# A change to a kernel

A Trainium2 kernel in raw Bass. Each change is traced through the code before it is run; then its result is given, and at the end why.

## The inputs

From the reference program:

~~~python
kernel_name = 'mk_adaln_d1_jaxref_r8_1d7159'
~~~

The reference program's inputs, by name, type and shape:

~~~text
L0_attn_x: float32 [16, 256, 128]
L0_attn_Wq: float32 [128, 128]
L0_attn_Wk: float32 [128, 128]
L0_attn_Wv: float32 [128, 128]
L0_attn_Wo: float32 [128, 128]
L0_ffn_Wqkv: float32 [6, 128, 3072]
L0_ffn_q_scale: float32 [6, 64]
L0_ffn_k_scale: float32 [6, 64]
L0_ffn_Wo: float32 [6, 1024, 128]
L0_ffn_ln_g: float32 [6, 128]
L0_ffn_ln_b: float32 [6, 128]
L0_ffn_W1: float32 [6, 128, 682]
L0_ffn_b1: float32 [6, 682]
L0_ffn_W2: float32 [6, 341, 128]
L0_ffn_b2: float32 [6, 128]
L0_c: float32 [16, 128]
L0_wmod: float32 [128, 768]
~~~

## The kernel

This version passes the check below. Parts that the changes do not touch are left out, as marked.

~~~python
from contextlib import ExitStack
import numpy as np
import concourse.bass as bass
from concourse import mybir
F32 = mybir.dt.float32
BF16 = mybir.dt.bfloat16
ACT = mybir.ActivationFunctionType
ALU = mybir.AluOpType
AX = mybir.AxisListType
P = 128
D = 128
B, S = 16, 256
TPB = S // P
NT = B * TPB
DEPTH = 6
H, DH = 16, 64
INNER = H * DH
PAIRS = H // 2
WIN = 32
WIDE = WIN + P
F = 341
FCH = [(0, 128), (128, 128), (256, 85)]
HPC = 8
CH = HPC * DH
KQ = 4
AT = NT + 1
YT = NT + 2
OT = 2 * NT + 1
FT = 4
NF = NT // FT
MASKED = -1.0e30
EPS = 1e-5
RMS_SCALE = float(D) ** -0.5
POOL_SETUP = 9
QK_SCALE = 8.0
ATT1_SCALE = float(D) ** -0.5
CR = 2
CHUNK_COL = [INNER, 0, INNER + CH, CH, 2 * INNER, 2 * INNER + CH]
def build(nc, a_x, a_wq, a_wk, a_wv, a_wo, f_wqkv, f_qs, f_ks, f_wo, f_g, f_b, f_w1, f_b1, f_w2, f_b2,
          c_in, wmod, ident_in, masks_in, center_in, rope_in, out):
    with ExitStack() as ctx:
        def sb(name, shape, dt=F32):
            return ctx.enter_context(nc.sbuf_tensor(name, shape, dt))
        def sem(name):
            return ctx.enter_context(nc.semaphore(name))
        bank = [ctx.enter_context(nc.psum_tensor(f"bank{i}", [P, 512], F32)) for i in range(8)]
# ... lines 47 to 53 left out
        neg_half = sb("neg_half", [P, HPC])
# ... lines 55 to 111 left out
        rc = sb("rc", [P, 2, CH])
        rs = sb("rs", [P, 2, CH])
        rsum = sb("rsum", [P, 2, CH])
        rot = sb("rot", [P, CH])
        n2 = sb("n2", [P, KQ, HPC])
        n2g = sb("n2g", [P, KQ, HPC])
        rn = sb("rn", [P, 2, KQ, HPC])
# ... lines 119 to 125 left out
        psm = sb("psm", [P, 2, 2])
        pinv = sb("pinv", [P, 2, 2])
# ... lines 128 to 147 left out
        xs_ready, xT_done, yT_ready = (sem(n) for n in ("xs_ready", "xT_done", "yT_ready"))
        chunk_done, sq_done, prod_done, red_done = (sem(n) for n in ("chunk_done", "sq_done", "prod_done", "red_done"))
        rsum_done, guard_done, rn_done, rot_done = (sem(n) for n in ("rsum_done", "guard_done", "rn_done", "rot_done"))
        rot_turned, t_copied, v_done = (sem(n) for n in ("rot_turned", "t_copied", "v_done"))
        ktail_done, vtail_done = sem("ktail_done"), sem("vtail_done")
        sims_done, max_done, shift_done, exp_done, inv_done, norm_done = (
            sem(n) for n in ("sims_done", "max_done", "shift_done", "exp_done", "inv_done", "norm_done"))
# ... lines 155 to 163 left out
        G = [bank[0], bank[1]]
        T = bank[2]
        SIM = [bank[3], bank[4]]
        PT = bank[5]
        O = bank[6]
        Z = bank[7]
        FH = [(bank[5], bank[6]), (bank[0], bank[1])]
        FT_B, FYC, FHT, FZ = bank[2], bank[3], bank[4], bank[7]
        N_CONST, N_ATTN, N_FFN = 12, 4, 7
        DA, AA, PA, GA = 26, 12, 7, 4
        def settle(eng):
            eng.wait_ge(pool_setup, POOL_SETUP)
# ... lines 176 to 213 left out
        def _(pool):
            for s in (xs_ready, rsum_done, guard_done, rn_done, rot_done, f_var, f_rstd, f_hm):
                pool.sem_inc(s, CR)
            nc.gpsimd.memset(neg_half[:], -0.5).then_inc(pool_setup, 1)
            nc.gpsimd.memset(eps[:], EPS).then_inc(pool_setup, 1)
            nc.gpsimd.memset(x[:, 0, :], 0.0).then_inc(pool_setup, 1)
            nc.gpsimd.memset(x[:, NT + 1:, :], 0.0).then_inc(pool_setup, 1)
            nc.gpsimd.memset(oT[:], 0.0).then_inc(pool_setup, 1)
            nc.gpsimd.memset(yTf[:, :, :, 0:1], 0.0).then_inc(pool_setup, 1)
            nc.gpsimd.memset(yT[:, :, 0:1], 0.0).then_inc(pool_setup, 1)
            pool.wait_ge(pool_setup, POOL_SETUP - 2)
            nc.gpsimd.memset(qT[0:DH, :, 1], 0.0).then_inc(pool_setup, 1)
            pool.wait_ge(pool_setup, POOL_SETUP - 1)
            nc.gpsimd.memset(qT[DH:P, :, 0], 0.0).then_inc(pool_setup, 1)
            pool.wait_ge(pool_setup, POOL_SETUP)
            with pool.Fori(0, B) as b:
                for half in range(2):
                    pool.wait_ge(m_act, b * AA + (3, AA)[half])
                    nc.gpsimd.tensor_tensor(var1[:], ssq[:], eps[:, 0:TPB], ALU.add).then_inc(m_pool, 1)
                    pool.wait_ge(m_pool, b * GA + (2 * half + 1))
                    nc.gpsimd.tensor_tensor(rstd[:], var1[:], neg_half[:, 0:TPB], ALU.pow).then_inc(m_pool, 1)
            def load_x(tile):
                nc.gpsimd.tensor_copy(xs[:], x[:, tile, :].rearrange("p a d -> p (a d)")).then_inc(xs_ready, 1)
            def rotate(a, following, par):
                for c in range(KQ):
                    n = a * KQ + c
                    slot = c % 2
                    pool.wait_ge(prod_done, n + (1 + CR))
                    if slot:
                        pool.wait_ge(rot_turned, n + (CR - 1))
                    nc.gpsimd.tensor_tensor(rsum[:, slot, :], rc[:, slot, :], rs[:, slot, :], ALU.add).then_inc(rsum_done, 1)
                    if c == 0:
                        load_x(following)
                    settle(pool)
                    pool.wait_ge(red_done, n + (1 + CR))
                    nc.gpsimd.tensor_scalar(n2g[:, c, :], n2[:, c, :], 1e-24, None, ALU.max).then_inc(guard_done, 1)
                    pool.wait_ge(guard_done, n + (1 + CR))
                    nc.gpsimd.tensor_tensor(rn[:, par, c, :], n2g[:, c, :], neg_half[:], ALU.pow).then_inc(rn_done, 1)
                    if slot == 0:
                        pool.wait_ge(rn_done, n + (1 + CR))
                        pool.wait_ge(rot_turned, n + (CR - 1))
                        nc.gpsimd.tensor_tensor(
                            rot[:].rearrange("p (h d) -> p h d", d=DH),
                            rsum[:, slot, :].rearrange("p (h d) -> p h d", d=DH),
                            rn[:, par, c, :, None].to_broadcast([P, HPC, DH]), ALU.mult).then_inc(rot_done, 1)
            with pool.Fori(0, DEPTH) as L:
                pool.wait_ge(attn_w_in, (L + 1) * (16 * N_ATTN))
                pool.wait_ge(x_full, (L + 1) * B)
                for i in range(4):
                    s = scales[:, i // 2, :].rearrange("p (x d) -> p x d", x=2)
                    if i % 2:
                        s = s[:, ::-1, :]
                    for t in range(TPB):
                        nc.gpsimd.tensor_tensor(
                            tables[:, i, t, :].rearrange("p (x d) -> p x d", x=2),
                            rope[:, i, t, :].rearrange("p (x d) -> p x d", x=2), s, ALU.mult).then_inc(tables_done, 1)
                load_x(bass.ds(1, 1))
                rotate(L * AT, bass.ds(2, 1), 0)
                with pool.Fori(0, B) as j:
                    for par in range(2):
                        rotate(L * AT + j * 2 + par + 1, bass.ds(j * 2 + par + 3, 1), 1 - par)
                def rstd_ffn(k, slot):
                    pool.wait_ge(f_ss, k * FT + (FT + CR))
                    nc.gpsimd.tensor_tensor(vaf[:], ssf[:], eps[:, 0:FT], ALU.add).then_inc(f_var, 1)
                    pool.wait_ge(f_var, k + (1 + CR))
                    nc.gpsimd.tensor_tensor(rsf[:, slot, :], vaf[:], neg_half[:, 0:FT], ALU.pow).then_inc(f_rstd, 1)
                rstd_ffn(L * (NF + 1), 0)
                with pool.Fori(0, NF // 2) as f:
                    for slot in range(2):
                        k = L * (NF + 1) + f * 2 + slot
                        m = (L * NF + f * 2 + slot) * FT
                        for i in range(FT):
                            pool.wait_ge(f_gelu, m + (i + 1 + CR))
                            pool.wait_ge(f_hT, m + (i - 1 + CR))
                            nc.gpsimd.tensor_tensor(hm[:, i % 2, :], ha[:, i % 2, :], gg[:, i % 2, :], ALU.mult).then_inc(f_hm, 1)
                            if i == 1:
                                rstd_ffn(k + 1, 1 - slot)
        @block.scalar
        def _(act):
# ... lines 293 to 318 left out
                act.wait_ge(m_dve, b * DA + 24)
                nc.scalar.activation(sqj[:, 0, :], xc[:, 0, :], ACT.Square, scale=RMS_SCALE, accum_out=ssq[:, 0:1]).then_inc(m_act, 1)
                nc.scalar.activation(sqj[:, 1, :], xc[:, 1, :], ACT.Square, scale=RMS_SCALE, accum_out=ssq[:, 1:2]).then_inc(m_act, 1)
            def exps(g, s, N, par):
                act.wait_ge(shift_done, g + (s + 1 + CR))
                act.wait_ge(pt_done, g + (s - 1 + CR))
                slot = s % 2
                for h in range(2):
                    c, col = (1 if s < 4 else 3), (2 * s + h) % HPC
                    last = nc.scalar.activation(pr[:, slot, h, 0:N], SIM[slot][:, h * N:(h + 1) * N], ACT.Exp,
                                                scale=rn[:, par, c, col:col + 1], bias=shift[:, slot, h:h + 1],
                                                accum_out=psm[:, slot, h:h + 1])
                last.then_inc(exp_done, 1)
            def pt_copy(g, s, par):
                act.wait_ge(pt_done, g + (s + 1 + CR))
                act.wait_ge(pv_done, g + (s - 1 + CR))
                n = 2 * P + (2 * WIN if par else 0)
                nc.scalar.activation(pT[:, s % 2, 0:n], PT[:, 0:n], ACT.Copy).then_inc(pt_copied, 1)
            def o_copy(pairs, u, w, half):
                act.wait_ge(pv_done, pairs + CR)
                act.wait_ge(wo_done, w + ((0 if half else 1) + CR))
                nc.scalar.activation(oT[:, 4 * half:4 * half + 4, :], O[:].rearrange("p (c t) -> p c t", c=4),
                                     ACT.Copy).then_inc(o_copied, 1)
            def y_copy(y, par):
                if par:
                    act.wait_ge(xT_done, y + (1 + CR))
                    act.wait_ge(yT_ready, y + CR)
                    nc.scalar.activation(yT[64:P, 1, 0:1], yT[64:P, 0, P:P + 1], ACT.Copy)
                else:
                    act.wait_ge(xT_done, y + (1 + CR))
                nc.scalar.activation(yT[0:64, par, 0:P], T[0:64, 0:P], ACT.Copy)
                nc.scalar.activation(yT[64:P, par, 1:P + 1], T[64:P, 0:P], ACT.Copy).then_inc(yT_ready, 1)
            def square(a, c):
                act.wait_ge(chunk_done, a * 6 + (c + 1 + CR))
                act.wait_ge(red_done, a * KQ + (c - 1 + CR))
                nc.scalar.activation(sq[:, c % 2, :], G[c % 2][:], ACT.Square).then_inc(sq_done, 1)
            def t_copy(a, c, par):
                act.wait_ge(rot_turned, a * KQ + (c + 1 + CR))
                half = slice(4 * (c // 2), 4 * (c // 2) + 4)
                src = T[:].rearrange("p (c t) -> p c t", c=4)
                if c % 2:
                    nc.scalar.activation(qT[0:DH, par, 0, half, :], src[0:DH], ACT.Copy)
                    nc.scalar.activation(qT[DH:P, par, 1, half, :], src[DH:P], ACT.Copy).then_inc(t_copied, 1)
                    return
                if par:
                    dst = kTo[:, half, WIN:WIDE]
                else:
                    dst = kTe[:, half, :]
                nc.scalar.activation(dst, src, ACT.Copy).then_inc(t_copied, 1)
            def v_copy(a, c, par):
                act.wait_ge(chunk_done, a * 6 + (KQ + c + 1 + CR))
                nc.scalar.activation(v[:, par, c * CH:(c + 1) * CH], G[c % 2][:], ACT.Copy).then_inc(v_done, 1)
            def tile(b, a, y, w, u, par, batch):
                g = b * PAIRS
                N = WIDE if par else P
                nxt = 1 - par
                exps(g, 0, N, par)
                for s in range(PAIRS):
                    if s + 1 < PAIRS:
                        exps(g, s + 1, N, par)
                    pt_copy(g, s, par)
                    if s == 0:
                        o_copy(g, u, w, 1)
                        t_copy(a - 1, 3, par)
                        square(a, 0)
                    if s == 1:
                        square(a, 1)
                    if s == 2:
                        y_copy(y + 1, par)
                    if s == 3:
                        if nxt:
                            act.wait_ge(sims_done, g + (5 + CR))
                            nc.scalar.activation(kTo[:, :, 0:WIN], kTe[:, :, P - WIN:P], ACT.Copy).then_inc(ktail_done, 1)
                        square(a, 2)
                    if s == 4:
                        square(a, 3)
                        t_copy(a, 0, nxt)
                    if s == 5:
                        o_copy(g + 4, u + 1, w, 0)
                        t_copy(a, 1, nxt)
                    if s == 6:
                        if not nxt:
                            act.wait_ge(vtail_done, batch * 16 + 16)
                        v_copy(a, 0, nxt)
                    if s == 7:
                        t_copy(a, 2, nxt)
                v_copy(a, 1, nxt)
            with act.Fori(0, DEPTH) as L:
                y_copy(L * YT, 0)
                for c in range(KQ):
# ... lines 409 to 412 left out
                    t_copy(L * AT, c, 0)
                y_copy(L * YT + 1, 1)
                t_copy(L * AT, 2, 0)
                with act.Fori(0, B) as j:
                    for par in range(2):
                        t = j * 2 + par
                        tile(L * NT + t, L * AT + t + 1, L * YT + t + 1, L * (NT + 1) + t, L * OT + t * 2, par, L * B + j)
                t_copy(L * AT + NT, 3, 0)
                o_copy((L + 1) * (NT * PAIRS), (L + 1) * OT - 1, L * (NT + 1) + NT, 1)
                act.wait_ge(w1c_mm, L + (1 + CR))
                nc.scalar.activation(w1c[:, 0:F], bank[0][:, 0:F], ACT.Copy)
                nc.scalar.activation(w1c[:, F:2 * F], bank[1][:, 0:F], ACT.Copy).then_inc(w1c_done, 1)
                def front(k, slot):
                    act.wait_ge(f_xT, k + (1 + CR))
                    turned = FT_B[:].rearrange("p (b t) -> p b t", b=FT // TPB)
                    nc.scalar.activation(yTf[0:64, slot, :, 0:S], turned[0:64], ACT.Copy)
                    nc.scalar.activation(yTf[64:P, slot, :, 1:S + 1], turned[64:P], ACT.Copy).then_inc(f_yT, 1)
                def squares(k):
                    act.wait_ge(f_yc, k + (1 + CR))
                    for i in range(FT):
                        nc.scalar.activation(sqf[:, i, :], FYC[:, i * P:(i + 1) * P], ACT.Square, scale=RMS_SCALE,
                                             accum_out=ssf[:, i:i + 1]).then_inc(f_ss, 1)
# ... lines 435 to 453 left out
        def _(dve):
# ... lines 455 to 470 left out
            with dve.Fori(0, B) as b:
# ... lines 472 to 474 left out
                def centred(first, src):
                    nc.vector.tensor_reduce(tsum[:], src, AX.X, ALU.add).then_inc(m_dve, 1)
                    dve.wait_ge(m_dve, at + first)
                    nc.vector.tensor_scalar(nmean[:], tsum[:], -1.0 / D, None, ALU.mult).then_inc(m_dve, 1)
                    dve.wait_ge(m_dve, at + (first + 1))
                    nc.vector.tensor_tensor(xc[:], src, nmean[:, :, None].to_broadcast([P, TPB, D]),
                                            ALU.add).then_inc(m_dve, 1)
# ... lines 482 to 505 left out
                nc.vector.tensor_reduce(nm1[:, 1:2], bank[6][:, P:P + S], AX.X, ALU.max, negate=True).then_inc(m_dve, 1)
                dve.wait_ge(m_dve, at + 15)
                nc.vector.tensor_scalar(nms1[:], nm1[:], ATT1_SCALE, None, ALU.mult).then_inc(m_dve, 1)
                dve.wait_ge(m_act, b * AA + 8)
                nc.vector.reciprocal(rin1[:], sum1[:]).then_inc(m_dve, 1)
                dve.wait_ge(m_dve, at + 17)
                nc.vector.tensor_scalar(p1[:, 0:P], p1[:, 0:P], rin1[:, 0:1], None, ALU.mult).then_inc(m_dve, 1)
                nc.vector.tensor_scalar(p1[:, P:P + S], p1[:, P:P + S], rin1[:, 1:2], None, ALU.mult).then_inc(m_dve, 1)
                dve.wait_ge(m_pe, b * PA + 7)
                nc.vector.tensor_tensor(att1[:], bank[1][:, 0:S].rearrange("p (t d) -> p t d", t=TPB),
                                        ga[:, None, :].to_broadcast([P, TPB, D]), ALU.mult).then_inc(m_dve, 1)
                dve.wait_ge(m_dve, at + 20)
                nc.vector.tensor_tensor(xn[:], x1[:, tiles, :], att1[:], ALU.add).then_inc(m_dve, 1)
                dve.wait_ge(m_dve, at + 21)
                centred(22, xn[:])
                nc.vector.tensor_copy(x1[:, tiles, :], xn[:])
                dve.wait_ge(m_pool, b * GA + 4)
                for t in range(TPB):
                    nc.vector.scalar_tensor_tensor(out=h1[:, t, :], in0=xc[:, t, :], scalar=rstd[:, t:t + 1], in1=mod[:, 4, :],
                                                   op0=ALU.mult, op1=ALU.mult).then_inc(m_dve, 1)
                dve.wait_ge(m_dve, at + 26)
                nc.vector.tensor_tensor(x[:, stream, :], h1[:], mod[:, 3:4, :].to_broadcast([P, TPB, D]), ALU.add).then_inc(x_full, 1)
            def products(a, c, par):
                dve.wait_ge(sq_done, a * KQ + (c + 1 + CR))
                dve.wait_ge(rsum_done, a * KQ + (c - 1 + CR))
                slot, which = c % 2, 2 * (c % 2)
                nc.vector.tensor_tensor(rc[:, slot, :].rearrange("p (h d) -> p h d", d=DH),
                                        G[slot][:].rearrange("p (h d) -> p h d", d=DH),
                                        tables[:, which, par:par + 1, :].to_broadcast([P, HPC, DH]), ALU.mult)
                nc.vector.tensor_tensor(
                    rs[:, slot, :].rearrange("p (h x d) -> p h x d", x=2, d=DH // 2),
                    G[slot][:].rearrange("p (h x d) -> p h x d", x=2, d=DH // 2)[:, :, ::-1, :],
                    tables[:, which + 1, par:par + 1, :].to_broadcast([P, HPC, DH]).rearrange("p h (x d) -> p h x d", x=2),
                    ALU.mult).then_inc(prod_done, 1)
            def norms(a, c):
                dve.wait_ge(sq_done, a * KQ + (c + 1 + CR))
                nc.vector.tensor_reduce(n2[:, c, :], sq[:, c % 2, :].rearrange("p (h d) -> p h d", d=DH), AX.X,
                                        ALU.add).then_inc(red_done, 1)
            def maxima(g, s, N):
                dve.wait_ge(sims_done, g + (s + 1 + CR))
                nc.vector.tensor_reduce(nmax[:, s % 2, :], SIM[s % 2][:, 0:2 * N].rearrange("p (h n) -> p h n", h=2), AX.X,
                                        ALU.max, negate=True).then_inc(max_done, 1)
            def shifts(g, a, s, par):
                dve.wait_ge(max_done, g + (s + 1 + CR))
                if s % 4 == 0:
                    dve.wait_ge(rn_done, a * KQ + ((4 if s else 2) + CR))
                c, col = (1 if s < 4 else 3), (2 * s) % HPC
                nc.vector.tensor_tensor(shift[:, s % 2, :], nmax[:, s % 2, :], rn[:, par, c, col:col + 2],
                                        ALU.mult).then_inc(shift_done, 1)
            def normalise(g, s, N):
                slot = s % 2
                dve.wait_ge(exp_done, g + (s + 1 + CR))
                nc.vector.reciprocal(pinv[:, slot, :], psm[:, slot, :]).then_inc(inv_done, 1)
                dve.wait_ge(inv_done, g + (s + 1 + CR))
                for h in range(2):
                    last = nc.vector.tensor_scalar(pr[:, slot, h, 0:N], pr[:, slot, h, 0:N], pinv[:, slot, h:h + 1], None, ALU.mult)
                last.then_inc(norm_done, 1)
            def update(w, at):
                dve.wait_ge(wo_done, w + (1 + CR))
                xt = x[:, at, :].rearrange("p a d -> p (a d)")
                nc.vector.tensor_tensor(xt, Z[:, 0:D], xt, ALU.add).then_inc(x_upd, 1)
            def tile(b, a, w, par, at):
                g = b * PAIRS
                N = WIDE if par else P
                nxt = 1 - par
                for s in range(2):
                    maxima(g, s, N)
                    shifts(g, a - 1, s, par)
                normalise(g, 0, N)
                chunk_of = {1: 0, 2: 1, 4: 2, 5: 3}
                for s in range(PAIRS):
                    if s + 2 < PAIRS:
                        maxima(g, s + 2, N)
                    if s in chunk_of:
                        products(a, chunk_of[s], nxt)
                    if s + 2 < PAIRS:
                        shifts(g, a - 1, s + 2, par)
                    if s + 1 < PAIRS:
                        normalise(g, s + 1, N)
                    if s in chunk_of:
                        norms(a, chunk_of[s])
                    if s == 3:
                        update(w, at)
            with dve.Fori(0, DEPTH) as L:
                dve.wait_ge(tables_done, L * 8 + 8)
                for c in range(KQ):
                    products(L * AT, c, 0)
                    norms(L * AT, c)
                with dve.Fori(0, B) as j:
                    for par in range(2):
                        t = j * 2 + par
                        tile(L * NT + t, L * AT + t + 1, L * (NT + 1) + t, par, bass.ds(t, 1))
                update(L * (NT + 1) + NT, bass.ds(NT, 1))
                dve.wait_ge(ffn_w_in, (L + 1) * (16 * N_FFN))
                nc.vector.tensor_scalar(w1g[:], w1[:], lng[:, 0:1], None, ALU.mult)
                nc.vector.tensor_copy(lnb_l[:], lnb[:, 0:1].to_broadcast([P, P])).then_inc(w1g_done, 1)
                dve.wait_ge(x_upd, (L + 1) * (NT + 1) + CR)
                dve.wait_ge(bias_mm, L + (1 + CR))
                nc.vector.tensor_tensor(bias1[:, 0:F], bank[5][:, 0:F], b1r[:, 0:F], ALU.add)
                nc.vector.tensor_tensor(bias1[:, F:2 * F], bank[6][:, 0:F], b1r[:, F:2 * F], ALU.add).then_inc(bias_done, 1)
                def front(k, slot, at):
                    nc.vector.tensor_tensor(xbf[:, slot], x[:, at, :], b2r[:, None, :].to_broadcast([P, FT, D]), ALU.add)
                    nc.vector.tensor_copy(xsf[:], x[:, at, :]).then_inc(f_xs, 1)
                front(L * (NF + 1), 0, bass.ds(1, FT))
                with dve.Fori(0, NF // 2) as f:
# ... lines 611 to 640 left out
        def _(pe):
# ... lines 642 to 682 left out
            def x_turn(y):
                pe.wait_ge(xs_ready, y + (1 + CR))
                nc.tensor.transpose(T[:, 0:P], xs[:], ident[:]).then_inc(xT_done, 1)
            def chunk(a, y, c, par):
                if c == 0:
                    pe.wait_ge(yT_ready, y + (1 + CR))
                if c < 2:
                    pe.wait_ge(v_done, a * 2 + (c - 1 + CR))
                else:
                    pe.wait_ge(prod_done, a * KQ + (c - 1 + CR))
                mm(G[c % 2][:], yT[:, par, 0:P], wqkv[:, CHUNK_COL[c]:CHUNK_COL[c] + CH],
                   start=True, stop=True).then_inc(chunk_done, 1)
            def turn(a, c):
                if c % 2:
                    pe.wait_ge(rsum_done, a * KQ + (c + 1 + CR))
                    src = rsum[:, 1, :]
                else:
                    pe.wait_ge(rot_done, a * 2 + (c // 2 + 1 + CR))
                    src = rot[:]
                for i in range(4):
                    last = nc.tensor.transpose(T[:, i * P:(i + 1) * P], src[:, i * P:(i + 1) * P], ident[:])
                last.then_inc(rot_turned, 1)
            def sims(g, a, s, par, batch):
                if s == 0:
                    pe.wait_ge(t_copied, a * KQ + (2 + CR))
                    if par:
                        pe.wait_ge(ktail_done, batch + (1 + CR))
                if s == 4:
                    pe.wait_ge(t_copied, a * KQ + (4 + CR))
                pe.wait_ge(exp_done, g + (s - 1 + CR))
                N = WIDE if par else P
                kT, mask = (kTo, mask_odd) if par else (kTe, mask_even)
                bk = SIM[s % 2]
                mm(bk[:, 0:2 * N].rearrange("p (h n) -> p h n", h=2), identb[:], mask[:, None, :].to_broadcast([P, 2, N]),
                   start=True, stop=False, skip_group_check=True)
                for h in range(2):
                    last = mm(bk[:, h * N:(h + 1) * N], qT[:, par, h, s, :], kT[:, s, :], start=False, stop=(h == 1),
                              skip_group_check=True)
                last.then_inc(sims_done, 1)
            def p_turn(g, s, par):
                pe.wait_ge(norm_done, g + (s + 1 + CR))
                pe.wait_ge(pt_copied, g + (s + CR))
                slot = s % 2
                own = WIN if par else 0
                for h in range(2):
                    last = nc.tensor.transpose(PT[:, h * P:(h + 1) * P], pr[:, slot, h, own:own + P], ident[:])
                if par:
                    for h in range(2):
                        last = nc.tensor.transpose(PT[0:WIN, 2 * P + h * WIN:2 * P + (h + 1) * WIN], pr[0:WIN, slot, h, 0:WIN],
                                                   ident[0:WIN, 0:WIN])
                last.then_inc(pt_done, 1)
            def outputs(g, a, u, s, par, batch):
                pe.wait_ge(pt_copied, g + (s + 1 + CR))
                if s == 0:
                    pe.wait_ge(v_done, a * 2 + (1 + CR))
                    if par:
                        pe.wait_ge(vtail_done, batch * 16 + 16)
                if s == 4:
                    pe.wait_ge(v_done, a * 2 + (2 + CR))
# ... lines 742 to 753 left out
            def project(u, w):
                pe.wait_ge(o_copied, u + (1 + CR))
                pe.wait_ge(x_upd, w + CR)
                for c in range(PAIRS):
                    last = mm(Z[:, 0:D], oT[:, c, :], wo[:, c, :], start=(c == 0), stop=(c == PAIRS - 1))
                last.then_inc(wo_done, 1)
            def tile(b, a, y, w, u, par, batch):
                g = b * PAIRS
                nxt = 1 - par
                chunk_of = {0: 0, 1: 1, 3: 2, 4: 3, 6: 4, 7: 5}
                sims(g, a - 1, 0, par, batch)
                sims(g, a - 1, 1, par, batch)
                for s in range(PAIRS):
                    if s + 2 < PAIRS:
                        sims(g, a - 1, s + 2, par, batch)
                    if s in chunk_of:
                        chunk(a, y, chunk_of[s], nxt)
                    p_turn(g, s, par)
                    if s == 0:
                        pe.wait_ge(t_copied, a * KQ + (CR - 1))
                        turn(a - 1, 3)
                    if s == 2:
                        pe.wait_ge(t_copied, a * KQ + CR)
                        x_turn(y + 1)
                    if s == 4:
                        pe.wait_ge(yT_ready, y + (2 + CR))
                        turn(a, 0)
                    if s == 5:
                        pe.wait_ge(t_copied, a * KQ + (1 + CR))
                        turn(a, 1)
                    if s == 7:
                        pe.wait_ge(t_copied, a * KQ + (2 + CR))
                        turn(a, 2)
                    if s >= 1:
                        outputs(g, a - 1, u, s - 1, par, batch)
                    if s == 2:
                        project(u, w)
                outputs(g, a - 1, u, PAIRS - 1, par, batch)
            with pe.Fori(0, DEPTH) as L:
# ... lines 793 to 797 left out
                turn(L * AT, 0)
                pe.wait_ge(t_copied, L * (AT * KQ) + (1 + CR))
                turn(L * AT, 1)
                pe.wait_ge(t_copied, L * (AT * KQ) + (2 + CR))
                x_turn(L * YT + 1)
                pe.wait_ge(yT_ready, L * YT + (2 + CR))
                turn(L * AT, 2)
                with pe.Fori(0, B) as j:
                    for par in range(2):
                        t = j * 2 + par
                        tile(L * NT + t, L * AT + t + 1, L * YT + t + 1, L * (NT + 1) + t, L * OT + t * 2, par, L * B + j)
                pe.wait_ge(t_copied, (L + 1) * (AT * KQ) + (CR - 1))
                turn(L * AT + NT, 3)
                project((L + 1) * OT - 1, L * (NT + 1) + NT)
                pe.wait_ge(x_upd, (L + 1) * (NT + 1) + CR)
                pe.wait_ge(v_done, (L + 1) * (2 * AT) + CR)
                pe.wait_ge(t_copied, (L + 1) * (KQ * AT) + CR)
                pe.wait_ge(w1g_done, L + (1 + CR))
                for i in range(2):
# ... lines 817 to 823 left out
                def x_turns(k):
                    pe.wait_ge(f_xs, k + (1 + CR))
                    for i in range(FT):
                        last = nc.tensor.transpose(FT_B[:, i * P:(i + 1) * P], xsf[:, i, :], ident[:])
                    last.then_inc(f_xT, 1)
                def centred_rows(k, slot):
                    pe.wait_ge(f_yT, k + (1 + CR))
                    pe.wait_ge(f_ss, k * FT + CR)
                    for i in range(FT):
                        last = mm(FYC[:, i * P:(i + 1) * P], yTf[:, slot, i // TPB, (i % TPB) * P:(i % TPB + 1) * P], center[:],
                                  start=True, stop=True)
                    last.then_inc(f_yc, 1)
                def hidden(m, slot, i):
                    pe.wait_ge(f_hb, m + (i - 1 + CR))
                    for half in (1, 0):
                        last = mm(FH[i % 2][half][:, 0:F], yTf[:, slot, i // TPB, (i % TPB) * P:(i % TPB + 1) * P],
                                  w1c[:, half * F:(half + 1) * F], start=True, stop=True)
                    last.then_inc(f_h, 1)
# ... lines 842 to 891 left out
_INS = ['L0_attn_x', 'L0_attn_Wq', 'L0_attn_Wk', 'L0_attn_Wv', 'L0_attn_Wo', 'L0_ffn_Wqkv', 'L0_ffn_q_scale',
        'L0_ffn_k_scale', 'L0_ffn_Wo', 'L0_ffn_ln_g', 'L0_ffn_ln_b', 'L0_ffn_W1', 'L0_ffn_b1', 'L0_ffn_W2',
        'L0_ffn_b2', 'L0_c', 'L0_wmod']
def kernel(**inputs):
# ... lines 896 to 900 left out
    for name, a in named:
        arrays[f"in_{name}"] = a
        args.append(nc.dram_tensor(f"in_{name}", a.shape, mybir.dt.from_np(a.dtype), kind="ExternalInput").ap())
    args.append(nc.dram_tensor("out_0", (B, S, D), F32, kind="ExternalOutput").ap())
# ... lines 905 to 908 left out
~~~

## The check

Each version is built for the chip and then run in the instruction-level simulator with its race detector on. The run must end, and the outputs must be finite and agree with the reference within bounds. A version can fail by a data race, a semaphore race, a deadlock, NaN or inf, wrong values, a read of memory that it has not written, or a refusal by the build. The simulator fills memory that was never written with NaN and refuses most reads of bytes that still belong to an earlier tile. The race detector takes semaphore waits and drains, with what follows from them, as order. Queue order serves between TensorE's matmuls and transposes, except in the row-tile case below; on another engine it does not order a compute instruction's write after an earlier compute instruction's read, whatever the distance. It also counts as data races, when nothing orders them, two engines on one PSUM bank and 32-partition quadrant, reads included; two matmuls from different row tiles of one tiling mode into one bank and quadrant; and two Pool instructions in which different Q7 cores both read or both write the same 16 partitions, the cores being counted from each operand's start partition. A wait on an engine's compute instruction covers its earlier compute instructions. Most reads of SBUF or PSUM bytes last written under another tensor's name are refused, padding included.

## Change 1, to the kernel above

~~~diff
--- before.py
+++ after.py
@@ -25,6 +25,7 @@
 KQ = 4
 AT = NT + 1
 YT = NT + 2
+ST = NT * PAIRS + 2
 OT = 2 * NT + 1
 FT = 4
 NF = NT // FT
@@ -35,7 +36,7 @@
 QK_SCALE = 8.0
 ATT1_SCALE = float(D) ** -0.5
 CR = 2
-CHUNK_COL = [INNER, 0, INNER + CH, CH, 2 * INNER, 2 * INNER + CH]
+CHUNK_COL = [0, INNER, CH, INNER + CH, 2 * INNER, 2 * INNER + CH]
 def build(nc, a_x, a_wq, a_wk, a_wv, a_wo, f_wqkv, f_qs, f_ks, f_wo, f_g, f_b, f_w1, f_b1, f_w2, f_b2,
           c_in, wmod, ident_in, masks_in, center_in, rope_in, out):
     with ExitStack() as ctx:
@@ -234,28 +235,34 @@
                     nc.gpsimd.tensor_tensor(rstd[:], var1[:], neg_half[:, 0:TPB], ALU.pow).then_inc(m_pool, 1)
             def load_x(tile):
                 nc.gpsimd.tensor_copy(xs[:], x[:, tile, :].rearrange("p a d -> p (a d)")).then_inc(xs_ready, 1)
-            def rotate(a, following, par):
-                for c in range(KQ):
-                    n = a * KQ + c
-                    slot = c % 2
-                    pool.wait_ge(prod_done, n + (1 + CR))
-                    if slot:
-                        pool.wait_ge(rot_turned, n + (CR - 1))
-                    nc.gpsimd.tensor_tensor(rsum[:, slot, :], rc[:, slot, :], rs[:, slot, :], ALU.add).then_inc(rsum_done, 1)
-                    if c == 0:
-                        load_x(following)
-                    settle(pool)
-                    pool.wait_ge(red_done, n + (1 + CR))
-                    nc.gpsimd.tensor_scalar(n2g[:, c, :], n2[:, c, :], 1e-24, None, ALU.max).then_inc(guard_done, 1)
-                    pool.wait_ge(guard_done, n + (1 + CR))
-                    nc.gpsimd.tensor_tensor(rn[:, par, c, :], n2g[:, c, :], neg_half[:], ALU.pow).then_inc(rn_done, 1)
-                    if slot == 0:
-                        pool.wait_ge(rn_done, n + (1 + CR))
-                        pool.wait_ge(rot_turned, n + (CR - 1))
-                        nc.gpsimd.tensor_tensor(
-                            rot[:].rearrange("p (h d) -> p h d", d=DH),
-                            rsum[:, slot, :].rearrange("p (h d) -> p h d", d=DH),
-                            rn[:, par, c, :, None].to_broadcast([P, HPC, DH]), ALU.mult).then_inc(rot_done, 1)
+            def rotary_sum(a, c):
+                n = a * KQ + c
+                pool.wait_ge(prod_done, n + (1 + CR))
+                if c % 2 == 0:
+                    pool.wait_ge(rot_turned, n + (CR - 1))
+                nc.gpsimd.tensor_tensor(rsum[:, c % 2, :], rc[:, c % 2, :], rs[:, c % 2, :], ALU.add).then_inc(rsum_done, 1)
+            def norm_factor(a, c, par):
+                settle(pool)
+                pool.wait_ge(red_done, a * KQ + (c + 1 + CR))
+                done = a * KQ + (c + (0 if c % 2 else 2) + CR)
+                nc.gpsimd.tensor_scalar(n2g[:, c, :], n2[:, c, :], 1e-24, None, ALU.max).then_inc(guard_done, 1)
+                pool.wait_ge(guard_done, done)
+                nc.gpsimd.tensor_tensor(rn[:, par, c, :], n2g[:, c, :], neg_half[:], ALU.pow).then_inc(rn_done, 1)
+            def rotate(a, y, following, par):
+                settle(pool)
+                pool.wait_ge(xT_done, y + (1 + CR))
+                load_x(following)
+                for c in (0, 2):
+                    rotary_sum(a, c)
+                    rotary_sum(a, c + 1)
+                    norm_factor(a, c + 1, par)
+                    pool.wait_ge(rn_done, a * KQ + (c + 1 + CR))
+                    pool.wait_ge(rot_turned, a * KQ + (c + CR))
+                    nc.gpsimd.tensor_tensor(
+                        rot[:].rearrange("p (h d) -> p h d", d=DH),
+                        rsum[:, 1, :].rearrange("p (h d) -> p h d", d=DH),
+                        rn[:, par, c + 1, :, None].to_broadcast([P, HPC, DH]), ALU.mult).then_inc(rot_done, 1)
+                    norm_factor(a, c, par)
             with pool.Fori(0, DEPTH) as L:
                 pool.wait_ge(attn_w_in, (L + 1) * (16 * N_ATTN))
                 pool.wait_ge(x_full, (L + 1) * B)
@@ -268,10 +275,10 @@
                             tables[:, i, t, :].rearrange("p (x d) -> p x d", x=2),
                             rope[:, i, t, :].rearrange("p (x d) -> p x d", x=2), s, ALU.mult).then_inc(tables_done, 1)
                 load_x(bass.ds(1, 1))
-                rotate(L * AT, bass.ds(2, 1), 0)
+                rotate(L * AT, L * YT, bass.ds(2, 1), 0)
                 with pool.Fori(0, B) as j:
                     for par in range(2):
-                        rotate(L * AT + j * 2 + par + 1, bass.ds(j * 2 + par + 3, 1), 1 - par)
+                        rotate(L * AT + j * 2 + par + 1, L * YT + j * 2 + par + 1, bass.ds(j * 2 + par + 3, 1), 1 - par)
                 def rstd_ffn(k, slot):
                     pool.wait_ge(f_ss, k * FT + (FT + CR))
                     nc.gpsimd.tensor_tensor(vaf[:], ssf[:], eps[:, 0:FT], ALU.add).then_inc(f_var, 1)
@@ -319,12 +326,13 @@
                 act.wait_ge(m_dve, b * DA + 24)
                 nc.scalar.activation(sqj[:, 0, :], xc[:, 0, :], ACT.Square, scale=RMS_SCALE, accum_out=ssq[:, 0:1]).then_inc(m_act, 1)
                 nc.scalar.activation(sqj[:, 1, :], xc[:, 1, :], ACT.Square, scale=RMS_SCALE, accum_out=ssq[:, 1:2]).then_inc(m_act, 1)
-            def exps(g, s, N, par):
-                act.wait_ge(shift_done, g + (s + 1 + CR))
+            def exps(e, g, s, par):
+                N = WIDE if par else P
+                act.wait_ge(shift_done, e + (s + 1 + CR))
                 act.wait_ge(pt_done, g + (s - 1 + CR))
                 slot = s % 2
                 for h in range(2):
-                    c, col = (1 if s < 4 else 3), (2 * s + h) % HPC
+                    c, col = (0 if s < 4 else 2), (2 * s + h) % HPC
                     last = nc.scalar.activation(pr[:, slot, h, 0:N], SIM[slot][:, h * N:(h + 1) * N], ACT.Exp,
                                                 scale=rn[:, par, c, col:col + 1], bias=shift[:, slot, h:h + 1],
                                                 accum_out=psm[:, slot, h:h + 1])
@@ -356,7 +364,7 @@
                 act.wait_ge(rot_turned, a * KQ + (c + 1 + CR))
                 half = slice(4 * (c // 2), 4 * (c // 2) + 4)
                 src = T[:].rearrange("p (c t) -> p c t", c=4)
-                if c % 2:
+                if c % 2 == 0:
                     nc.scalar.activation(qT[0:DH, par, 0, half, :], src[0:DH], ACT.Copy)
                     nc.scalar.activation(qT[DH:P, par, 1, half, :], src[DH:P], ACT.Copy).then_inc(t_copied, 1)
                     return
@@ -368,33 +376,35 @@
             def v_copy(a, c, par):
                 act.wait_ge(chunk_done, a * 6 + (KQ + c + 1 + CR))
                 nc.scalar.activation(v[:, par, c * CH:(c + 1) * CH], G[c % 2][:], ACT.Copy).then_inc(v_done, 1)
-            def tile(b, a, y, w, u, par, batch):
+            def tile(e, b, a, y, w, u, par, batch):
                 g = b * PAIRS
-                N = WIDE if par else P
                 nxt = 1 - par
-                exps(g, 0, N, par)
                 for s in range(PAIRS):
                     if s + 1 < PAIRS:
-                        exps(g, s + 1, N, par)
+                        exps(e, g, s + 1, par)
+                    else:
+                        exps(e + PAIRS, g + PAIRS, 0, nxt)
+                    if s == 0:
+                        o_copy(g, u, w, 1)
+                    if s == 5:
+                        o_copy(g + 4, u + 1, w, 0)
                     pt_copy(g, s, par)
                     if s == 0:
-                        o_copy(g, u, w, 1)
+                        square(a, 0)
                         t_copy(a - 1, 3, par)
-                        square(a, 0)
                     if s == 1:
                         square(a, 1)
                     if s == 2:
                         y_copy(y + 1, par)
                     if s == 3:
                         if nxt:
-                            act.wait_ge(sims_done, g + (5 + CR))
+                            act.wait_ge(sims_done, e + (5 + CR))
                             nc.scalar.activation(kTo[:, :, 0:WIN], kTe[:, :, P - WIN:P], ACT.Copy).then_inc(ktail_done, 1)
                         square(a, 2)
                     if s == 4:
                         square(a, 3)
                         t_copy(a, 0, nxt)
                     if s == 5:
-                        o_copy(g + 4, u + 1, w, 0)
                         t_copy(a, 1, nxt)
                     if s == 6:
                         if not nxt:
@@ -402,7 +412,7 @@
                         v_copy(a, 0, nxt)
                     if s == 7:
                         t_copy(a, 2, nxt)
-                v_copy(a, 1, nxt)
+                        v_copy(a, 1, nxt)
             with act.Fori(0, DEPTH) as L:
                 y_copy(L * YT, 0)
                 for c in range(KQ):
@@ -413,10 +423,12 @@
                     t_copy(L * AT, c, 0)
                 y_copy(L * YT + 1, 1)
                 t_copy(L * AT, 2, 0)
+                exps(L * ST, L * (NT * PAIRS), 0, 0)
                 with act.Fori(0, B) as j:
                     for par in range(2):
                         t = j * 2 + par
-                        tile(L * NT + t, L * AT + t + 1, L * YT + t + 1, L * (NT + 1) + t, L * OT + t * 2, par, L * B + j)
+                        tile(L * ST + t * PAIRS, L * NT + t, L * AT + t + 1, L * YT + t + 1, L * (NT + 1) + t, L * OT + t * 2, par, L * B + j)
+                exps(L * ST + NT * PAIRS, (L + 1) * (NT * PAIRS), 1, 0)
                 t_copy(L * AT + NT, 3, 0)
                 o_copy((L + 1) * (NT * PAIRS), (L + 1) * OT - 1, L * (NT + 1) + NT, 1)
                 act.wait_ge(w1c_mm, L + (1 + CR))
@@ -528,7 +540,7 @@
             def products(a, c, par):
                 dve.wait_ge(sq_done, a * KQ + (c + 1 + CR))
                 dve.wait_ge(rsum_done, a * KQ + (c - 1 + CR))
-                slot, which = c % 2, 2 * (c % 2)
+                slot, which = c % 2, 2 - 2 * (c % 2)
                 nc.vector.tensor_tensor(rc[:, slot, :].rearrange("p (h d) -> p h d", d=DH),
                                         G[slot][:].rearrange("p (h d) -> p h d", d=DH),
                                         tables[:, which, par:par + 1, :].to_broadcast([P, HPC, DH]), ALU.mult)
@@ -541,22 +553,25 @@
                 dve.wait_ge(sq_done, a * KQ + (c + 1 + CR))
                 nc.vector.tensor_reduce(n2[:, c, :], sq[:, c % 2, :].rearrange("p (h d) -> p h d", d=DH), AX.X,
                                         ALU.add).then_inc(red_done, 1)
-            def maxima(g, s, N):
-                dve.wait_ge(sims_done, g + (s + 1 + CR))
+            def maxima(e, s, par):
+                N = WIDE if par else P
+                dve.wait_ge(sims_done, e + (s + 1 + CR))
                 nc.vector.tensor_reduce(nmax[:, s % 2, :], SIM[s % 2][:, 0:2 * N].rearrange("p (h n) -> p h n", h=2), AX.X,
                                         ALU.max, negate=True).then_inc(max_done, 1)
-            def shifts(g, a, s, par):
-                dve.wait_ge(max_done, g + (s + 1 + CR))
+            def shifts(e, a, s, par):
+                dve.wait_ge(max_done, e + (s + 1 + CR))
                 if s % 4 == 0:
                     dve.wait_ge(rn_done, a * KQ + ((4 if s else 2) + CR))
-                c, col = (1 if s < 4 else 3), (2 * s) % HPC
+                c, col = (0 if s < 4 else 2), (2 * s) % HPC
                 nc.vector.tensor_tensor(shift[:, s % 2, :], nmax[:, s % 2, :], rn[:, par, c, col:col + 2],
                                         ALU.mult).then_inc(shift_done, 1)
-            def normalise(g, s, N):
+            def inverses(e, s):
+                dve.wait_ge(exp_done, e + (s + 1 + CR))
+                nc.vector.reciprocal(pinv[:, s % 2, :], psm[:, s % 2, :]).then_inc(inv_done, 1)
+            def normalise(e, s, par):
+                N = WIDE if par else P
                 slot = s % 2
-                dve.wait_ge(exp_done, g + (s + 1 + CR))
-                nc.vector.reciprocal(pinv[:, slot, :], psm[:, slot, :]).then_inc(inv_done, 1)
-                dve.wait_ge(inv_done, g + (s + 1 + CR))
+                dve.wait_ge(inv_done, e + (s + 1 + CR))
                 for h in range(2):
                     last = nc.vector.tensor_scalar(pr[:, slot, h, 0:N], pr[:, slot, h, 0:N], pinv[:, slot, h:h + 1], None, ALU.mult)
                 last.then_inc(norm_done, 1)
@@ -564,37 +579,38 @@
                 dve.wait_ge(wo_done, w + (1 + CR))
                 xt = x[:, at, :].rearrange("p a d -> p (a d)")
                 nc.vector.tensor_tensor(xt, Z[:, 0:D], xt, ALU.add).then_inc(x_upd, 1)
-            def tile(b, a, w, par, at):
-                g = b * PAIRS
-                N = WIDE if par else P
+            def tile(e, a, w, par, at):
                 nxt = 1 - par
-                for s in range(2):
-                    maxima(g, s, N)
-                    shifts(g, a - 1, s, par)
-                normalise(g, 0, N)
                 chunk_of = {1: 0, 2: 1, 4: 2, 5: 3}
+                steps = [(e, a - 1, s, par) for s in range(PAIRS)] + [(e + PAIRS, a, s, nxt) for s in range(2)]
                 for s in range(PAIRS):
-                    if s + 2 < PAIRS:
-                        maxima(g, s + 2, N)
+                    me, ma, ms, mp = steps[s + 2]
+                    ne, _, ns, n_par = steps[s + 1]
+                    maxima(me, ms, mp)
+                    inverses(ne, ns)
+                    shifts(me, ma, ms, mp)
+                    normalise(ne, ns, n_par)
+                    if s == 3:
+                        update(w, at)
                     if s in chunk_of:
                         products(a, chunk_of[s], nxt)
-                    if s + 2 < PAIRS:
-                        shifts(g, a - 1, s + 2, par)
-                    if s + 1 < PAIRS:
-                        normalise(g, s + 1, N)
-                    if s in chunk_of:
                         norms(a, chunk_of[s])
-                    if s == 3:
-                        update(w, at)
             with dve.Fori(0, DEPTH) as L:
                 dve.wait_ge(tables_done, L * 8 + 8)
                 for c in range(KQ):
                     products(L * AT, c, 0)
                     norms(L * AT, c)
+                for s in range(2):
+                    maxima(L * ST, s, 0)
+                    shifts(L * ST, L * AT, s, 0)
+                inverses(L * ST, 0)
+                normalise(L * ST, 0, 0)
                 with dve.Fori(0, B) as j:
                     for par in range(2):
                         t = j * 2 + par
-                        tile(L * NT + t, L * AT + t + 1, L * (NT + 1) + t, par, bass.ds(t, 1))
+                        tile(L * ST + t * PAIRS, L * AT + t + 1, L * (NT + 1) + t, par, bass.ds(t, 1))
+                inverses(L * ST + NT * PAIRS, 1)
+                normalise(L * ST + NT * PAIRS, 1, 0)
                 update(L * (NT + 1) + NT, bass.ds(NT, 1))
                 dve.wait_ge(ffn_w_in, (L + 1) * (16 * N_FFN))
                 nc.vector.tensor_scalar(w1g[:], w1[:], lng[:, 0:1], None, ALU.mult)
@@ -693,23 +709,23 @@
                 mm(G[c % 2][:], yT[:, par, 0:P], wqkv[:, CHUNK_COL[c]:CHUNK_COL[c] + CH],
                    start=True, stop=True).then_inc(chunk_done, 1)
             def turn(a, c):
-                if c % 2:
+                if c % 2 == 0:
                     pe.wait_ge(rsum_done, a * KQ + (c + 1 + CR))
-                    src = rsum[:, 1, :]
+                    src = rsum[:, 0, :]
                 else:
                     pe.wait_ge(rot_done, a * 2 + (c // 2 + 1 + CR))
                     src = rot[:]
                 for i in range(4):
                     last = nc.tensor.transpose(T[:, i * P:(i + 1) * P], src[:, i * P:(i + 1) * P], ident[:])
                 last.then_inc(rot_turned, 1)
-            def sims(g, a, s, par, batch):
+            def sims(e, a, s, par, batch):
                 if s == 0:
                     pe.wait_ge(t_copied, a * KQ + (2 + CR))
                     if par:
                         pe.wait_ge(ktail_done, batch + (1 + CR))
                 if s == 4:
                     pe.wait_ge(t_copied, a * KQ + (4 + CR))
-                pe.wait_ge(exp_done, g + (s - 1 + CR))
+                pe.wait_ge(exp_done, e + (s - 1 + CR))
                 N = WIDE if par else P
                 kT, mask = (kTo, mask_odd) if par else (kTe, mask_even)
                 bk = SIM[s % 2]
@@ -719,8 +735,8 @@
                     last = mm(bk[:, h * N:(h + 1) * N], qT[:, par, h, s, :], kT[:, s, :], start=False, stop=(h == 1),
                               skip_group_check=True)
                 last.then_inc(sims_done, 1)
-            def p_turn(g, s, par):
-                pe.wait_ge(norm_done, g + (s + 1 + CR))
+            def p_turn(e, g, s, par):
+                pe.wait_ge(norm_done, e + (s + 1 + CR))
                 pe.wait_ge(pt_copied, g + (s + CR))
                 slot = s % 2
                 own = WIN if par else 0
@@ -757,18 +773,21 @@
                 for c in range(PAIRS):
                     last = mm(Z[:, 0:D], oT[:, c, :], wo[:, c, :], start=(c == 0), stop=(c == PAIRS - 1))
                 last.then_inc(wo_done, 1)
-            def tile(b, a, y, w, u, par, batch):
+            def tile(e, b, a, y, w, u, par, batch):
                 g = b * PAIRS
                 nxt = 1 - par
                 chunk_of = {0: 0, 1: 1, 3: 2, 4: 3, 6: 4, 7: 5}
-                sims(g, a - 1, 0, par, batch)
-                sims(g, a - 1, 1, par, batch)
                 for s in range(PAIRS):
                     if s + 2 < PAIRS:
-                        sims(g, a - 1, s + 2, par, batch)
+                        sims(e, a - 1, s + 2, par, batch)
+                    if s == 5:
+                        pe.wait_ge(t_copied, a * KQ + (1 + CR))
+                        turn(a, 1)
                     if s in chunk_of:
                         chunk(a, y, chunk_of[s], nxt)
-                    p_turn(g, s, par)
+                    p_turn(e, g, s, par)
+                    if s + 2 >= PAIRS:
+                        sims(e + PAIRS, a, s + 2 - PAIRS, nxt, batch)
                     if s == 0:
                         pe.wait_ge(t_copied, a * KQ + (CR - 1))
                         turn(a - 1, 3)
@@ -778,9 +797,6 @@
                     if s == 4:
                         pe.wait_ge(yT_ready, y + (2 + CR))
                         turn(a, 0)
-                    if s == 5:
-                        pe.wait_ge(t_copied, a * KQ + (1 + CR))
-                        turn(a, 1)
                     if s == 7:
                         pe.wait_ge(t_copied, a * KQ + (2 + CR))
                         turn(a, 2)
@@ -802,14 +818,18 @@
                 x_turn(L * YT + 1)
                 pe.wait_ge(yT_ready, L * YT + (2 + CR))
                 turn(L * AT, 2)
+                sims(L * ST, L * AT, 0, 0, L * B)
+                sims(L * ST, L * AT, 1, 0, L * B)
                 with pe.Fori(0, B) as j:
                     for par in range(2):
                         t = j * 2 + par
-                        tile(L * NT + t, L * AT + t + 1, L * YT + t + 1, L * (NT + 1) + t, L * OT + t * 2, par, L * B + j)
+                        tile(L * ST + t * PAIRS, L * NT + t, L * AT + t + 1, L * YT + t + 1, L * (NT + 1) + t, L * OT + t * 2, par,
+                             L * B + j)
                 pe.wait_ge(t_copied, (L + 1) * (AT * KQ) + (CR - 1))
                 turn(L * AT + NT, 3)
                 project((L + 1) * OT - 1, L * (NT + 1) + NT)
                 pe.wait_ge(x_upd, (L + 1) * (NT + 1) + CR)
+                pe.wait_ge(exp_done, (L + 1) * ST + CR)
                 pe.wait_ge(v_done, (L + 1) * (2 * AT) + CR)
                 pe.wait_ge(t_copied, (L + 1) * (KQ * AT) + CR)
                 pe.wait_ge(w1g_done, L + (1 + CR))
~~~

### Trace

1. The hunks, in order.
 - `ST = NT * PAIRS + 2` = 258 is added: attention steps per layer.
 - `CHUNK_COL` makes even chunks q and odd chunks k.
 - Pool: `rotate` is split into `rotary_sum`, `norm_factor` and a `rot` product from `rsum[:, 1]`. `load_x` moves first, behind `xT_done`.
 - ACT: `exps` takes counter `e` and `rn` columns 0/2. `t_copy` parity flips, both `o_copy` calls move, `square(a, 0)` precedes `t_copy(a - 1, 3)`, and step 0 of the next tile is prefetched.
 - DVE: the `which` parity flips, `inverses` is split from `normalise`, `maxima`/`shifts` run two steps ahead across tiles, and `update` moves.
 - PE: `turn` parity flips, `sims` run ahead across tiles, `turn(a, 1)` moves up, and an `exp_done` wait precedes the FFN.

2. Is the q/k swap consistent everywhere? Old even chunks were k with tables 0,1; old odd chunks were q with tables 2,3. Now `which = 2 - 2 * (c % 2)` gives even (q) tables 2,3 and odd (k) tables 0,1. Even `turn` reads raw `rsum[:, 0]`, and even `t_copy` fills `qT`. Odd `turn` reads `rot`, and odd `t_copy` fills `kTe`/`kTo`. The q factor is in `rn` columns 0 and 2, which `shifts` and `exps` both read. The swap agrees.

3. Do Pool counts match the order 1, 0, 3, 2? `done` for c=1 is base+1, c=0 base+2, c=3 base+3, c=2 base+4. The `rot` product waits `rn_done` at base+1 and base+3, the first and third. `shifts` waits 2 for column 0 and 4 for column 2. Each names its own completion.

4. Can Pool overwrite `rsum` or `rot` too early? `rsum[:, 0]` waits `rot_turned` at n+CR-1, so turn n-2 is done, the slot's last reader. `rsum[:, 1]` is now read by Pool's own product. Queue order would not suffice, but `norm_factor(a, c, par)` follows it with a `guard_done` wait on a later Pool instruction, which covers the product. `rot` is rewritten after `rot_turned` at base+c+CR, so turn c-1 is done. The product's read of `rsum[:, 1]` is behind the `guard_done` wait inside `norm_factor(a, c + 1)`. Closed.

5. Can `norms` overwrite `n2` before Pool read it? For c=0, the preceding `products(a, 0)` waits `rsum_done` at base-1+CR, so `rotary_sum(a-1, 2)` is done. That came after `norm_factor(a-1, 0)`. For c=1, `rotary_sum(a-1, 3)` likewise follows `norm_factor(a-1, 1)`. For c=2, `rotary_sum(a, 0)` follows all of tile a-1. Closed.

6. Does the `xs` load stall? At L=0 the first load gives `xs_ready` 1. `rotate(..., L * YT)` waits `xT_done` 1 over the credit, then loads index 2; `x_turn(L * YT + 1)` needs `xs_ready` 2. Tile t waits the turn t+1 from tile t-1's s=2 (the prologue for t=0) and supplies turn t+2. Loads per layer: 1+1+32 = 34 = `YT`. Prologue Pool then needs products 0 and 1, and of the turns `rotary_sum(2)` needs only turn 0, which needs `rsum` 0. The first turn and chunk calls are in left-out lines, so their exact order is not judged.

7. Do the step counters agree? `sims`: 2 + 32*8 = 258. `exps`: 1 + 256 + 1 = 258. `maxima` and `shifts`: 2 + 256. `inverses` and `normalise`: 1 + 256 + 1. All equal `ST`. `pt_done` stays on `g`, 256 per layer, since the two extra steps have no `p_turn`.

8. Are the double buffers safe with the lead? `sims(k)` waits `exp_done` for exp k-2, so SIM bank, `nmax` and `shift` slots are free. `exps(k)` waits `pt_done` for p_turn k-2, freeing `pr`. At the tile end, `exps(e + PAIRS, g + PAIRS, 0, nxt)` waits p_turn 6, whose slot is 0. `psm` slot k%2 was read by `inverses(k-2)`, queued before `shifts(k)`, whose increment ACT awaits. `pinv` is rewritten by DVE after its own reads: `normalise(k-2)` leads to p_turn k-2, exp k, then `inverses(k)`, a semaphore chain. Closed.

9. Are keys and queries ready for prefetched steps? At PE s=6, `sims(..., 0)` waits `t_copied` base+2: `t_copy(a, 0)` at ACT s=4 and `t_copy(a, 1)` at s=5. An odd tile also waits `ktail_done` batch+1, incremented at s=3. Steps 0 and 1 read half 0 only. The tail copy reads all pairs of `kTe` after `sims_done` e+5; that step waited `t_copied` 4, so `t_copy(a - 1, 3)` is complete.

10. Can the moved waits make a cycle? PE s=5 `turn(a, 1)` needs `t_copy(a, 0)` at ACT s=4, which needs p_turn 4, chunk 3 and turn 0, all at PE s<=4, and `rot_done`, which needs products at DVE steps 1 and 2. ACT s=7 `exps` 8 needs `shifts` 8 at DVE step 6, after `sims` 8 at PE s=6. PE s=7 p_turn needs `normalise` 7 at DVE step 6. DVE step 7 then gets `sims` 9 after p_turn 7. `o_copy` at s=5 needs outputs 3, issued at PE s=4; the s=0 one needs the previous tile's outputs. No cycle appears.

11. What of the padding tile after t=31? It is even, with `x` memset to zero and yT column 0 zero, so q and k are 0. `n2g` is 1e-24 and `rn` is 1e12. Row maxima are 0, so `shift` is 0. Is -1e30*1e12 = -inf a fault? It exists only inside the ACTIVATE, and the Trainium skill's ScalarE page says exp sends -inf to 0. Stored `pr` and sums are finite, the sums at least 1, and no p_turn reads them. Whether the simulator objects to the internal overflow is the residual doubt.

12. Do the extra steps collide with the FFN or next layer? `pe.wait_ge(exp_done, (L + 1) * ST + CR)` precedes FFN writes to banks 3 and 4, and the exps follow the DVE reads. In the next layer, `exps` 0 awaits a `shift_done` queued after both extra `normalise` calls, covering `pr`, `psm` and `pinv`.

13. Forecast: no fault is found on printed lines. The riskiest new access is the padding tile's SIM bank traffic, closed by the `exp_done` wait on `ST`. A pass is expected, with the -inf intermediate and left-out prologue lines as the remaining risk.

Verdict before the run: it passes the check (chance of passing: 80 in 100).

### Result

The version produced NaN or inf.

~~~text
NonfiniteError: dt.float32@bank3_set:[[512, 128], [1, 128]]_scaled_and_biased has 12688 nonfinite elements, 77.44140625%
~~~

## Trying a fix

Step 11's residual doubt is the fault. Bank3 is `SIM[0]`, read by the prefetched padding `exps`; 12688 of 128 x 128 elements are exactly those outside a causal band 33 wide. Their scaled value must stay finite; shrinking `MASKED` achieves that and keeps the prefetch and the 1e-24 guard.

~~~diff
--- before.py
+++ after.py
@@ -30,5 +30,5 @@
 FT = 4
 NF = NT // FT
-MASKED = -1.0e30
+MASKED = -1.0e24
 EPS = 1e-5
 RMS_SCALE = float(D) ** -0.5
~~~

With `rn` capped at 1e12 by the guard, a masked score scales to -1e36, inside float32 for both padding steps. Real rows still scale to hugely negative numbers, so their exponentials stay zero and row maxima are unchanged. The use of `MASKED` is in left-out lines, likely the host masks. The main risk is a race in the prefetch or a layer boundary that the early stop hid; the trace closed those on the printed lines. Chance of passing: 84 in 100.

The patched version passed the check.

The run confirms that with `MASKED = -1.0e24` the nonfinite values are gone and nothing hidden behind them fails; the patched version was not run on a chip. The patch cures the overflow at its source, adds no order, and gives up neither the prefetch nor the guard. The 33-wide band in the cause is inferred from the element count, and that `MASKED` fills the masks is inferred too, because the lines that build them are left out; the run after the change of that one constant bears the second out. No other printed place needs mending.

## Why change 1 failed

The deciding rule is the check's: it lists NaN or inf as a failure, and the message shows that it looks at the value after scale and bias, before Exp. Before the change the padding tile's `rn` was computed, but no `exps` used it, so its 1e12 never met a masked score.

A chip would not be harmed: the Trainium skill's page "ScalarE: Activation LUTs" says exp of -inf after the affine gives 0 (measured), and no `p_turn` reads these rows.

The trace in hindsight. Step 11 had the fault and let it go. It wrote "Is -1e30*1e12 = -inf a fault? It exists only inside the ACTIVATE", then set against it the chip's exp of -inf and outputs that no `p_turn` reads, and left open only whether the simulator objects. That weighs stored results above the check's own list, which names NaN or inf and does not limit it to the outputs. With `MASKED`, the 1e-24 floor and the `scale=rn[:, par, c, col:col + 1]` argument all printed, the overflow should have decided the verdict rather than remain a "residual doubt". Step 13 then ranked the bank traffic above it.

The counts in steps 3, 6 and 7 hold: the order 1, 0, 3, 2, the 34 loads and the 258 steps per layer.

To carry over. When a prefetch makes attention run on a zero padding tile, multiply the mask constant by the largest guarded norm factor used as the activation's scale, and hold the product to the fp32 range, because this check rejects inf inside the activation even where exp would return 0.
